# Two transformer layers with self-attention, cross-attention and MLP in fp32

A Trainium2 kernel in raw Bass, and a series of changes to it. Each change is traced through the code, then its result is given.

The kernel runs two layers over two streams of 2048 tokens: projections, self-attention, cross-attention to 77 context rows, and an MLP, each in its own block with its own SBUF and PSUM buffers. In `cross_attention` each compute engine first runs the list `start` and then, for each of four chunks of 512 tokens, walks the same list `order`; entries with `ahead` 1 prepare the next chunk, and the last chunk skips them. PE fills PSUM banks, DVE and ACT empty them, Pool normalises the softmax and computes inverse roots, and SP moves tiles by DMA. `Tally` turns a chunk number and a count into a semaphore value, and `Ring.free` makes PE wait until the event two places back in a two-bank ring has been read. The ring therefore relies on each event being issued once per chunk, in list order.

## The inputs

The reference program's inputs, by name, type and shape:

~~~text
x: float32 [2, 2048, 512]
ctx_1024: float32 [2, 77, 512]
L0_xattn_sa_wq: float32 [512, 512]
L0_xattn_sa_wk: float32 [512, 512]
L0_xattn_sa_wv: float32 [512, 512]
L0_xattn_sa_wo: float32 [512, 512]
L0_xattn_ca_wq: float32 [512, 512]
L0_xattn_ca_wk: float32 [512, 512]
L0_xattn_ca_wv: float32 [512, 512]
L0_xattn_ca_wo: float32 [512, 512]
L0_xattn_g_sa: float32 [512]
L0_xattn_b_sa: float32 [512]
L0_xattn_g_qca: float32 [512]
L0_xattn_b_qca: float32 [512]
L0_xattn_g_kca: float32 [512]
L0_xattn_b_kca: float32 [512]
L0_xattn_g_vca: float32 [512]
L0_xattn_b_vca: float32 [512]
L0_xattn_g_out: float32 [512]
L0_xattn_b_out: float32 [512]
L0_xattn_ffn_w1: float32 [2048, 512]
L0_xattn_ffn_b1: float32 [2048]
L0_xattn_ffn_w2: float32 [512, 2048]
L0_xattn_ffn_b2: float32 [512]
L1_xattn_W_qkv: float32 [1536, 512]
L1_xattn_b_qkv: float32 [1536]
L1_xattn_W_o: float32 [512, 512]
L1_xattn_b_o: float32 [512]
L1_xattn_ln_gamma: float32 [512]
L1_xattn_ln_beta: float32 [512]
~~~

## The kernel

This version passes the check below. Parts that the changes do not touch are left out, as marked.

~~~python
from contextlib import ExitStack
import concourse.bass as bass
from concourse import mybir
F32 = mybir.dt.float32
F32R = mybir.dt.float32r
ALU = mybir.AluOpType
ACT = mybir.ActivationFunctionType
AX = mybir.AxisListType
P = 128
BATCH, SEQ, D = 2, 2048, 512
CTX = 77
HEADS, DH = 16, 32
DFF = 4 * D
KC = D // P
GROUP = P // DH
CHUNK = 512
TILES = CHUNK // P
CHUNKS = SEQ // CHUNK
KT = SEQ // P
BANKS = 8
EPS = 1e-5
SCALE = float(DH) ** -0.5
STREAMS = range(BATCH)
class Tally:
    def __init__(self, sem, per, credit=False, ahead=0):
        self.sem, self.per, self.start = sem, per, per if credit else ahead
        self.given = per - ahead if credit else 0
    def at(self, it, k):
        return it * self.per + (k + self.start)
class Chain:
    def __init__(self, eng, tally, it):
        self.eng, self.tally, self.it, self.n = eng, tally, it, 0
    def link(self, ins):
        self.n += 1
        return ins.then_inc(self.tally.sem, 1)
    def settle(self, alone=None):
        value = self.tally.at(self.it, self.n)
        if alone:
            alone.wait(self.eng, self.tally.sem, value)
        else:
            self.eng.wait_ge(self.tally.sem, value)
    def end(self):
        assert self.n == self.tally.per, (self.n, self.tally.per)
class Alone:
    def __init__(self, sem):
        self.sem = sem
    def wait(self, eng, sem, value):
        eng.wait_ge(sem, value)
        eng.sem_inc(self.sem, 1)
class Ring:
    def __init__(self, banks, readers, tallies):
        self.banks, self.readers, self.tallies = banks, readers, tallies
        assert len(readers) % banks == 0
        for r, t in tallies.items():
            assert t.per == readers.count(r), (r, t.per, readers.count(r))
    def bank(self, e):
        return e % self.banks
    def free(self, it, e):
        back = e - self.banks
        r = self.readers[back]
        n = self.readers[:back % len(self.readers)].count(r) + 1 - (self.tallies[r].per if back < 0 else 0)
        return self.tallies[r].sem, self.tallies[r].at(it, n)
# ... lines 63 to 69 left out
def transposes(pe, bank, src, kc, ident):
    for t in range(TILES):
        last = pe.transpose(bank[:, t * P:(t + 1) * P], src[:, t, kc * P:(kc + 1) * P], ident)
    return last
LN_STEPS = 3 * TILES
def make_constants(nc, ctx):
    ident = ctx.enter_context(nc.sbuf_tensor("ident", [P, P], F32))
    ones = ctx.enter_context(nc.sbuf_tensor("ones", [P, DH], F32))
    minus_half = ctx.enter_context(nc.sbuf_tensor("minus_half", [P, TILES], F32))
    made = ctx.enter_context(nc.semaphore("constants_made"))
# ... lines 80 to 89 left out
    sp_alone = Alone(ctx.enter_context(nc.semaphore("sync_waits")))
    dve_alone = Alone(ctx.enter_context(nc.semaphore("vector_waits")))
    return ident, ones, minus_half, sp_alone, dve_alone
def split_weights(nc, name, jobs, raw):
    with ExitStack() as ctx:
        loaded = [ctx.enter_context(nc.semaphore(f"{name}_w_loaded{i}")) for i in range(2)]
        hi_made = ctx.enter_context(nc.semaphore(f"{name}_w_hi"))
        lo_made = ctx.enter_context(nc.semaphore(f"{name}_w_lo"))
        block = ctx.enter_context(nc.Block())
        @block.sync
        def _(sp):
            for n, (src, hi, lo) in enumerate(jobs):
                if n >= 2:
                    sp.wait_ge(lo_made, n - 1)
                sp.dma_start(raw[n % 2][:], src).then_inc(loaded[n % 2], 16)
        @block.scalar
        def _(act):
            for n, (src, hi, lo) in enumerate(jobs):
                act.wait_ge(loaded[n % 2], 16 * (n // 2 + 1))
                act.activation(hi, raw[n % 2][:], ACT.Copy).then_inc(hi_made, 1)
        @block.vector
        def _(dve):
            for n, (src, hi, lo) in enumerate(jobs):
                dve.wait_ge(hi_made, n + 1)
                dve.tensor_tensor(lo, raw[n % 2][:], hi.bitcast(F32), ALU.subtract).then_inc(lo_made, 1)
            dve.wait_ge(lo_made, len(jobs))
def rows_of(a, t=TILES):
    return a.rearrange("(t p) n -> p t n", p=P)
def load_broadcast(eng, dst, src, sem):
    return eng.dma_start(dst, src.rearrange("(a n) -> a n", a=1).to_broadcast(list(dst.shape))).then_inc(sem, 16)
def project_qkv(nc, const, x, wq, wk, wv, gain_d, bias_d, scratch):
    ident, ones, minus_half, sp_alone, dve_alone = const
    xn_d, q_hi_d, q_lo_d, k_hi_d, k_lo_d, v_d = scratch
    with ExitStack() as ctx:
        def sb(name, shape, dt=F32):
            return ctx.enter_context(nc.sbuf_tensor("a_" + name, shape, dt))
        def tally(name, per, credit=False):
            return Tally(ctx.enter_context(nc.semaphore("a_" + name)), per, credit)
# ... lines 128 to 136 left out
        psum = ctx.enter_context(nc.psum_tensor("a_psum", [P, BANKS, 512], F32))
# ... lines 138 to 143 left out
        PER_STREAM = 4 * 4
        params = ctx.enter_context(nc.semaphore("a_params"))
# ... lines 146 to 157 left out
        def event(s, j):
            return s * PER_STREAM + j
        @block.scalar
        def _(act):
# ... lines 162 to 165 left out
            with act.Fori(0, CHUNKS) as it:
                for s in STREAMS:
                    act.wait_ge(normed[s].sem, normed[s].at(it, 0))
                    act.dma_start(xin[s][:], rows_of(x[bass.ds(it * CHUNK + s * SEQ, CHUNK), :])).then_inc(loaded[s].sem, 16)
                for s in STREAMS:
                    for j in range(12):
# ... lines 172 to 186 left out
        def _(dve):
            dve.sem_inc(emptied.sem, emptied.per)
            dve.wait_ge(params, 32)
            with dve.Fori(0, CHUNKS) as it:
                chain = Chain(dve, steps, it)
                for s in STREAMS:
                    dve.wait_ge(loaded[s].sem, loaded[s].at(it, 16))
                    dve.wait_ge(stored[s]["xn"].sem, stored[s]["xn"].at(it, 0))
                    x_, y_ = xin[s], xn[s]
                    for t in range(TILES):
# ... lines 197 to 211 left out
                    for j in range(PER_STREAM):
# ... lines 213 to 222 left out
                        else:
                            if c == 0:
                                dve.wait_ge(stored[s]["v"].sem, stored[s]["v"].at(it, 0))
                            dve.wait_ge(filled.sem, filled.at(it, e + 1))
                            dve.tensor_copy(vst[s][:, c, :], psum[:, ring.bank(e), :]).then_inc(emptied.sem, 1)
# ... lines 228 to 253 left out
        def _(sp):
# ... lines 255 to 257 left out
            with sp.Fori(0, CHUNKS) as it:
                for s in STREAMS:
                    tokens = bass.ds(it * CHUNK + s * SEQ, CHUNK)
                    sp_alone.wait(sp, normed[s].sem, normed[s].at(it, 1))
                    sp.dma_start(rows_of(xn_d[tokens, :]), xn[s][:]).then_inc(stored[s]["xn"].sem, 16)
                    for part, (n, hi_d, lo_d) in enumerate((("q", q_hi_d, q_lo_d), ("k", k_hi_d, k_lo_d))):
                        sp_alone.wait(sp, emptied.sem, emptied.at(it, event(s, 4 * part + 8)))
                        for d, buf in zip((hi_d, lo_d), stage[s][n]):
                            sp.dma_start(d[:, tokens].rearrange("(c p) n -> p c n", p=P),
                                         buf[:].bitcast(F32)).then_inc(stored[s][n].sem, 16)
                    sp_alone.wait(sp, emptied.sem, emptied.at(it, event(s, 16)))
                    sp.dma_start(rows_of(v_d[tokens, :]), vst[s][:]).then_inc(stored[s]["v"].sem, 16)
            for s in STREAMS:
                for n in ("xn", "q", "k", "v"):
                    sp_alone.wait(sp, stored[s][n].sem, stored[s][n].at(CHUNKS, 0))
def self_attention(nc, const, scratch, oT_d):
    ident, ones, minus_half, sp_alone, dve_alone = const
    xn_d, q_hi_d, q_lo_d, k_hi_d, k_lo_d, v_d = scratch
    STACK = 3 * DH
    ROWS = STACK + 2
    STEPS = BATCH * CHUNKS
    GROUPS = HEADS // GROUP
    QBUF, PBUF = 4, 4
    UNITS = TILES * GROUP * CHUNKS
    ALL_UNITS = UNITS + 1
    UB, SB = 3, 3
    UNIT_BANKS, SCORE_BANKS, O_BANK, L_BANK = 0, UB, UB + SB, UB + SB + 1
    DIRECT = (2, 5, 8, 11, 14)
    ADDED = [kt for kt in range(KT) if kt not in DIRECT]
    ADDS = len(ADDED) - 1
    NO_UNITS, TURN_AT = 2, 12
    SLOTS = [4 * (kt != NO_UNITS) + (kt - 1 in DIRECT) for kt in range(KT)]
    EARLY = ALL_UNITS - sum(SLOTS[:TURN_AT + 1])
    assert sum(SLOTS) == ALL_UNITS
    SUMS_AT = sum(SLOTS[:NO_UNITS]) - 1
    with ExitStack() as ctx:
        def sb(name, shape, dt=F32):
            return ctx.enter_context(nc.sbuf_tensor("b_" + name, shape, dt))
        def tally(name, per, credit=False):
            return Tally(ctx.enter_context(nc.semaphore("b_" + name)), per, credit)
# ... lines 298 to 308 left out
        psum = ctx.enter_context(nc.psum_tensor("b_psum", [P, BANKS, 512], F32))
# ... lines 310 to 326 left out
        ones_made = ctx.enter_context(nc.semaphore("b_ones_made"))
        block = ctx.enter_context(nc.Block())
        def tokens(q):
            return (q // CHUNKS) * SEQ + (q % CHUNKS) * CHUNK
        def units_of(q, last_group):
            todo = [(q + 1, u) for u in range(EARLY, ALL_UNITS)] + [(q + 2, u) for u in range(EARLY)]
            return [(a, u) for a, u in todo if a < STEPS or not last_group]
        def same_bank_before(n):
            per = STEPS * ALL_UNITS
            return n - UB if n >= UB else max(m for m in range(per - UB, per) if m % UB == n % UB) - per
# ... lines 337 to 342 left out
            def body(it):
                for q in range(STEPS):
                    for i, kt in enumerate(ADDED):
                        if i == 0:
                            continue
                        n, total = q * KT + kt, added[q % 2][:]
                        pool.wait_ge(exped.sem, exped.at(it, GROUP * (n + 1)))
                        if i == 1:
                            pool.wait_ge(l_done.sem, l_done.at(it, q - 1))
                            before = probs[(q * KT + ADDED[0]) % PBUF][:]
                        else:
                            pool.wait_ge(adds.sem, adds.at(it, q * ADDS + i - 1))
                            before = total
                        pool.tensor_tensor(total, before, probs[n % PBUF][:], ALU.add).then_inc(adds.sem, 1)
# ... lines 357 to 360 left out
        def _(sp):
# ... lines 362 to 376 left out
            def send_rows(it, q):
                sp_alone.wait(sp, rows_made.sem, rows_made.at(it, q + 1))
                for n, row in enumerate((row_hi[q % 2], row_lo[q % 2])):
                    sp.dma_start(qst[q % QBUF][STACK + n:STACK + n + 1].bitcast(F32),
                                 row[:].bitcast(F32)).then_inc(rows_loaded[q % QBUF].sem, 16)
            def store_o(it, q):
                sp_alone.wait(sp, o_made.sem, o_made.at(it, q + 1))
                sp.dma_start(oT_d[bass.ds(it * P, P), tokens(q):tokens(q) + CHUNK], o_sb[q % 2][:]).then_inc(
                    o_stored[q % 2].sem, 16)
            def body(it, last):
                for q in range(STEPS):
                    if q == 0:
                        sp_alone.wait(sp, pv_done.sem, pv_done.at(it, 0))
                        load_k(it, 1)
                    if q == CHUNKS and not last:
                        sp_alone.wait(sp, pv_done.sem, pv_done.at(it, CHUNKS * KT))
                        load_k(it + 1, 0)
                    if q + 2 < STEPS or not last:
                        sp_alone.wait(sp, pv_done.sem, pv_done.at(it, (q - 1) * KT))
                        load_q(*((it, q + 2) if q + 2 < STEPS else (it + 1, q + 2 - STEPS)))
                    if q >= 1:
                        store_o(it, q - 1)
                    if q + 1 < STEPS:
                        send_rows(it, q + 1)
                    elif not last:
                        send_rows(it + 1, 0)
                store_o(it, STEPS - 1)
# ... lines 404 to 410 left out
            for i in range(2):
                sp_alone.wait(sp, o_stored[i].sem, o_stored[i].at(GROUPS, 0))
        @block.tensor
        def _(pe):
# ... lines 415 to 433 left out
            def body(it, last_group):
                pending = None
                for q in range(STEPS):
                    todo = iter(units_of(q, last_group))
                    def units(n):
                        for _ in range(n):
                            step, u = next(todo, (0, None))
                            if u is not None:
                                unit(it, step, u)
                    pe.wait_ge(rows_loaded[q % QBUF].sem, rows_loaded[q % QBUF].at(it, 32 * (q // QBUF + 1)))
                    for kt in range(KT):
                        one = 0 if kt == NO_UNITS else 1
                        units(one)
                        scores(it, q, kt, 0)
                        scores(it, q, kt, 1)
                        units(one)
                        scores(it, q, kt, 2)
                        units(one)
                        if pending is not None:
                            pv(it, *pending, units)
                        scores(it, q, kt, 3)
                        if kt == NO_UNITS - 1 and q >= 1:
                            sum_added(it, q - 1)
                        units(one)
                        pending = (q, kt)
                pv(it, *pending, units)
                sum_added(it, STEPS - 1)
            def scores(it, q, kt, h):
                n = (q * KT + kt) * GROUP + h
                pe.wait_ge(exped.sem, exped.at(it, n - SB + 1))
                pe.matmul(psum[:, SCORE_BANKS + n % SB, :], kst[q // CHUNKS][:, h, kt * P:(kt + 1) * P],
                          qst[q % QBUF][:, h, :], start=True, stop=True).then_inc(scored.sem, 1)
            def pv(it, q, kt, units):
                b, n = q // CHUNKS, q * KT + kt
                if kt == 0:
# ... lines 469 to 496 left out
            def copy_o(it, q):
                act.wait_ge(pv_done.sem, pv_done.at(it, (q + 1) * KT))
                act.wait_ge(o_stored[q % 2].sem, o_stored[q % 2].at(it, 16 * (q // 2)))
                act.activation(o_sb[q % 2][:], psum[:, O_BANK, :], ACT.Copy).then_inc(o_copied.sem, 1)
            def body(it):
                for q in range(STEPS):
                    for kt in range(KT):
                        n = q * KT + kt
                        act.wait_ge(pv_done.sem, pv_done.at(it, n - PBUF + 1))
                        if (kt - PBUF) % KT in ADDED:
                            step, which = (q if kt >= PBUF else q - 1), ADDED.index((kt - PBUF) % KT)
                            act.wait_ge(adds.sem, adds.at(it, step * ADDS + max(which, 1)))
                        for h in range(GROUP):
                            act.wait_ge(scored.sem, scored.at(it, GROUP * n + h + 1))
                            act.activation(probs[n % PBUF][:, h, :], psum[:, SCORE_BANKS + (GROUP * n + h) % SB, :],
                                           ACT.Exp, scale=SCALE).then_inc(exped.sem, 1)
                        if kt == 0 and q >= 1:
                            copy_o(it, q - 1)
                copy_o(it, STEPS - 1)
# ... lines 516 to 548 left out
            def body(it, last):
                for q in range(STEPS):
                    todo = units_of(q, last)
                    for step, u in todo[:SUMS_AT]:
                        unit(it, step, u)
                    if q >= 1:
                        finish_o(it, q - 1)
                    for step, u in todo[SUMS_AT:]:
                        unit(it, step, u)
                finish_o(it, STEPS - 1)
# ... lines 559 to 563 left out
def context_keys(nc, const, name, ctx_d, wk_d, wv_d, norms, biases, kblk, values):
    ident, ones, minus_half, sp_alone, dve_alone = const
    with ExitStack() as ctx:
        def sb(n, shape, dt=F32):
            return ctx.enter_context(nc.sbuf_tensor(f"{name}_{n}", shape, dt))
        def sem(n):
            return ctx.enter_context(nc.semaphore(f"{name}_{n}"))
# ... lines 571 to 579 left out
        psum = ctx.enter_context(nc.psum_tensor(f"{name}_psum", [P, BANKS, 512], F32))
        loaded, zeroed, veps_made, rstd_made = sem("loaded"), sem("zeroed"), sem("veps_made"), sem("rstd_made")
        steps, normed, filled, emptied = sem("vector_steps"), sem("normed"), sem("filled"), sem("emptied")
        LOADS = 3 + (4 if norms else 0) + (2 if biases else 0)
# ... lines 584 to 665 left out
                for k in range(KC):
                    last = pe.matmul(psum[0:CTX, KC + b, :], xT[1][:, k, b * CTX:(b + 1) * CTX], w[1][:, k, :],
                                     start=(k == 0), stop=(k == KC - 1))
                last.then_inc(filled, 1)
def attention_order(first):
    tiles = BATCH * TILES
    places = {}
    def put(slot, place, steps):
        places.setdefault((slot, place), []).extend(steps)
    def steps(kind, ahead, s, which):
        return [(kind, ahead, s, j) for j in which]
    def projected(ahead, s, t):
        return [("out0", ahead, s, t)] + ([("n2", ahead, s, t - 1)] if t else []) + [("n1", ahead, s, t)]
    if first:
        put(4, 0, [("split", 1, 0, 0)])
        put(5, 0, projected(1, 0, 0))
        put(5, 1, projected(1, 0, 1))
        put(6, 0, projected(1, 0, 2))
        put(6, 1, projected(1, 0, 3) + [("split", 1, 1, 0), ("n2", 1, 0, 3)])
        put(7, 0, steps("turn", 1, 0, (0, 1)))
        put(7, 1, steps("turn", 1, 0, (2, 3)))
        put(8, 0, steps("q", 1, 0, (0, 1)))
        put(8, 1, steps("q", 1, 0, (2, 3)))
        put(9, 0, projected(1, 1, 0))
        put(9, 1, projected(1, 1, 1))
        put(10, 0, projected(1, 1, 2))
        put(10, 1, projected(1, 1, 3) + [("n2", 1, 1, 3)])
        put(0, 0, steps("turn", 0, 1, range(KC)))
        put(1, 0, steps("q", 0, 1, (0,)))
        put(2, 0, steps("q", 0, 1, (1,)))
        put(3, 0, steps("q", 0, 1, (2,)))
        put(3, 1, steps("q", 0, 1, (3,)))
    else:
        for ahead, s, turn, q in ((0, 1, 10, (0, 0, 1, 2)), (1, 0, 4, (5, 6, 8, 9))):
            put(turn, 0, steps("turn", 1, s, (0, 1)))
            put(turn, 1, steps("turn", 1, s, (2, 3)))
            for c in range(KC):
                put(q[c], 0, steps("q", ahead, s, (c,)))
    order = []
    for i in range(tiles + 4):
        def at(kind, tile, groups=(0,)):
            return [(kind, tile, g) for g in groups] if 0 <= tile < tiles else []
        if not first and i in (2, 2 + TILES):
            order.append(("residual", (i - 2) // TILES, 0))
        order += at("soft", i - 1) + at("scores", i) + ([] if first else at("n2", i - 4))
        order += at("pT", i - 2, (0, 1)) + at("out", i - 3) + at("pT", i - 2, (2,)) + places.get((i, 0), [])
        order += at("pT", i - 2, (3,)) + at("exp", i) + places.get((i, 1), []) + at("pv", i - 2)
    return order
def cross_attention(nc, const, name, first, x_d, out_d, oT_d, wo0_d, wq_d, wo_d, vectors, q_bias_d, kblk, values):
    ident, ones, minus_half, sp_alone, dve_alone = const
    GW = GROUP * CTX
    N = BATCH * TILES
    with ExitStack() as ctx:
        def sb(n, shape, dt=F32):
            return ctx.enter_context(nc.sbuf_tensor(f"{name}_{n}", shape, dt))
        def tally(n, per, credit=False):
            return Tally(ctx.enter_context(nc.semaphore(f"{name}_{n}")), per, credit)
        weights = ([("wo0", wo0_d)] if first else []) + [("wq", wq_d), ("wo", wo_d)]
        w = {n: (sb(n + "_hi", [P, KC, D], F32R), sb(n + "_lo", [P, KC, D], F32R)) for n, _ in weights}
        vec = [sb(f"vec{i}", [P, D]) for i in range(len(vectors))]
        q_bias = None if first else sb("q_bias", [P, KC])
        oT = sb("oT", [P, KC, CHUNK]) if first else None
# ... lines 728 to 731 left out
        probs = [sb(f"probs{i}", [P, HEADS, CTX]) for i in range(3)]
        pT = sb("pT", [CTX, HEADS, P])
        o2T = [[sb(f"o2T{p}{i}", [P, KC, P], F32R) for p in ("hi", "lo")] for i in range(2)]
        y = [sb(f"y{s}", [P, TILES, D]) for s in STREAMS]
# ... lines 736 to 739 left out
        psum = ctx.enter_context(nc.psum_tensor(f"{name}_psum", [P, BANKS, 512], F32))
        RING = 2
        PREP_BANKS, ATT_BANKS, S_BANK = 0, RING, 2 * RING
        split_weights(nc, name, [(d.rearrange("(c p) n -> p c n", p=P), w[n][0][:], w[n][1][:]) for n, d in weights], qT)
        order = attention_order(first)
        prep = [(kind, s, j) for s in STREAMS for kind in (("out0",) if first else ()) + ("turn", "q")
                for j in range(4)]
        att = [e for e in order if e[0] in ("pT", "out", "pv")]
        prep_readers = "".join({"out0": "D", "turn": "D", "q": "A"}[e[0]] for e in prep)
        att_readers = "".join({"out": "D", "pv": "D", "pT": "A"}[e[0]] for e in att)
        prep_filled, att_filled = tally("prep_filled", len(prep)), tally("att_filled", len(att))
        prep_read = {r: tally(f"prep_read_{r}", prep_readers.count(r), True) for r in "DA"}
        att_read = {r: tally(f"att_read_{r}", att_readers.count(r), True) for r in "DA"}
        prep_ring, att_ring = Ring(RING, prep_readers, prep_read), Ring(RING, att_readers, att_read)
        turn_hi, pv_hi = tally("turn_hi", BATCH * KC), tally("pv_hi", N)
        def was_read(it, e):
            events, readers, read = (prep, prep_readers, prep_read) if e in prep else (att, att_readers, att_read)
            n = events.index(e)
            return read[readers[n]].sem, read[readers[n]].at(it, readers[:n + 1].count(readers[n]))
        if first:
            oT_loaded, xin_loaded = tally("oT_loaded", 16 * BATCH), tally("xin_loaded", 16 * BATCH)
            oT_hi, oT_lo = tally("oT_hi", BATCH), tally("oT_lo", BATCH)
            prep_steps = tally("prep_steps", 3 * N)
        else:
            x_loaded = [tally(f"x_loaded{s}", 16) for s in STREAMS]
            y_loaded = [tally(f"y_loaded{s}", 16) for s in STREAMS]
            residual = tally("residual", BATCH)
        veps_made, rstd_made, normed = tally("veps_made", N), tally("rstd_made", N), tally("normed", N)
        scores_filled = tally("scores_filled", N)
        scores_emptied = tally("scores_emptied", N, True)
        exped, inverted, probs_made = tally("exped", N), tally("inverted", N), tally("probs_made", N)
        att_steps = tally("att_steps", (2 if first else 5) * N)
        stored = [tally(f"stored{s}", 16, True) for s in STREAMS]
        params = ctx.enter_context(nc.semaphore(f"{name}_params"))
        N_PARAMS = len(vectors) + (0 if first else 1)
        block = ctx.enter_context(nc.Block())
        PREPARING = ("split", "out0", "turn", "q")
        start = [("split", 0, s, 0) for s in STREAMS] if first else []
        for s in STREAMS:
            if first:
                for t in range(TILES):
                    start += [("out0", 0, s, t), ("n1", 0, s, t), ("n2", 0, s, t)]
            if s == 0 or not first:
                start += [("turn", 0, s, c) for c in range(KC)]
            if s == 0:
                start += [("q", 0, s, c) for c in range(KC)]
        def is_prep(e):
            return e[0] in PREPARING or (first and e[0] in ("n1", "n2"))
        def run(eng, prepare, attend):
            for kind, _, s, j in start:
                prepare(0, kind, s, j)
            def body(it, last):
                for e in order:
                    if is_prep(e):
                        kind, ahead, s, j = e
                        if not (last and ahead):
                            prepare(it + 1 if ahead else it, kind, s, j)
                    else:
                        attend(it, *e)
            with eng.Fori(0, CHUNKS - 1) as it:
                body(it, False)
            body(CHUNKS - 1, True)
        @block.sync
        def _(sp):
            for s in STREAMS:
                sp.sem_inc(stored[s].sem, stored[s].per)
            for v, d in zip(vec, vectors):
                load_broadcast(sp, v[:], d, params)
            if not first:
                sp.dma_start(q_bias[:], q_bias_d).then_inc(params, 16)
            def tokens(it, s):
                return bass.ds(it * CHUNK + s * SEQ, CHUNK)
            def load_oT(it, s, wait=True):
                if wait:
                    sp_alone.wait(sp, oT_lo.sem, oT_lo.at(it, s))
                sp.dma_start(oT[:], oT_d[:, tokens(it, s)].rearrange("(c p) n -> p c n", p=P)).then_inc(oT_loaded.sem, 16)
            def load_xin(it, s, wait=True):
                if wait:
                    sp_alone.wait(sp, *was_read(it - 1 + s, ("out0", 1 - s, TILES - 1)))
                sp.dma_start(xin[:], rows_of(x_d[tokens(it, s), :])).then_inc(xin_loaded.sem, 16)
            def load_x(it, s, wait=True):
                if wait:
                    sp_alone.wait(sp, *was_read(it - 1, ("turn", s, KC - 1)))
                sp.dma_start(x[s][:], rows_of(x_d[tokens(it, s), :])).then_inc(x_loaded[s].sem, 16)
            def load_y(it, s):
                sp_alone.wait(sp, stored[s].sem, stored[s].at(it, 0))
                sp.dma_start(y[s][:], rows_of(x_d[tokens(it, s), :])).then_inc(y_loaded[s].sem, 16)
            def store(it, s):
                if first:
                    sp_alone.wait(sp, *was_read(it, ("out", s * TILES + TILES - 1, 0)))
                else:
                    sp_alone.wait(sp, normed.sem, normed.at(it, (s + 1) * TILES))
                sp.dma_start(rows_of(out_d[tokens(it, s), :]), y[s][:]).then_inc(stored[s].sem, 16)
            def body(it, last):
                if first and not last:
                    load_oT(it + 1, 0)
                    load_xin(it + 1, 0)
                    load_oT(it + 1, 1)
                if not first and not last:
                    load_x(it + 1, 0)
                    load_x(it + 1, 1)
                store(it, 0)
                if not last:
                    load_xin(it + 1, 1) if first else load_y(it + 1, 0)
                store(it, 1)
                if not first and not last:
                    load_y(it + 1, 1)
            for s in STREAMS:
                if first:
                    load_oT(0, s, s > 0)
                    load_xin(0, s, s > 0)
                else:
                    load_x(0, s, False)
            if not first:
                for s in STREAMS:
                    load_y(0, s)
            with sp.Fori(0, CHUNKS - 1) as it:
                body(it, False)
            body(CHUNKS - 1, True)
            for s in STREAMS:
                sp_alone.wait(sp, stored[s].sem, stored[s].at(CHUNKS, 0))
        @block.gpsimd
        def _(pool):
            def inverse_root(it, n, t):
                pool.wait_ge(veps_made.sem, veps_made.at(it, n + 1))
                pool.tensor_tensor(rstd[:, t:t + 1], veps[:, t:t + 1], minus_half[:, 0:1], ALU.pow).then_inc(
                    rstd_made.sem, 1)
            def prepare(it, kind, s, j):
                if kind == "n1":
                    inverse_root(it, s * TILES + j, j)
            def attend(it, kind, i, g):
                if kind == "soft":
                    pool.wait_ge(inverted.sem, inverted.at(it, i + 1))
                    pool.tensor_tensor(probs[i % 3][:], probs[i % 3][:],
                                       row_inv[i % 2][:].unsqueeze(2).to_broadcast([P, HEADS, CTX]),
                                       ALU.mult).then_inc(probs_made.sem, 1)
                elif kind == "residual":
                    pool.wait_ge(y_loaded[i].sem, y_loaded[i].at(it, 16))
                    pool.tensor_tensor(y[i][:], y[i][:], vec[2][:].unsqueeze(1).to_broadcast([P, TILES, D]),
                                       ALU.add).then_inc(residual.sem, 1)
                elif kind == "out" and not first:
                    inverse_root(it, i, i % TILES)
            if not first:
                pool.wait_ge(params, 16 * N_PARAMS)
            run(pool, prepare, attend)
        @block.tensor
        def _(pe):
            def prepare(it, kind, s, j):
                if kind not in ("out0", "turn", "q"):
                    return
                n = prep.index((kind, s, j))
                bank = psum[:, PREP_BANKS + prep_ring.bank(n), :]
                if j == 0:
                    if kind == "out0":
                        pe.wait_ge(oT_lo.sem, oT_lo.at(it, s + 1))
                    elif kind == "q":
                        pe.wait_ge(*was_read(it, ("turn", s, KC - 1)))
                    elif first:
                        pe.wait_ge(normed.sem, normed.at(it, (s + 1) * TILES))
                    else:
                        pe.wait_ge(x_loaded[s].sem, x_loaded[s].at(it, 16))
                pe.wait_ge(*prep_ring.free(it, n))
                if kind == "out0":
# ... lines 903 to 912 left out
            def attend(it, kind, i, g):
# ... lines 914 to 932 left out
                elif kind == "pv":
                    pe.wait_ge(*was_read(it, ("pT", i, KC - 1)))
                    for c in range(KC):
                        for h in range(GROUP):
# ... lines 937 to 939 left out
                else:
                    pe.wait_ge(*was_read(it, ("pv", i, 0)))
                    hi, lo = o2T[i % 2]
                    last = split_product(pe, bank, [
# ... lines 944 to 984 left out
        def _(dve):
# ... lines 986 to 988 left out
            def norm_begin(chain, a, t):
                chain.link(dve.bn_stats(stats[:, t, :], a))
                chain.settle(dve_alone)
                chain.link(dve.bn_aggr(mv[:, t, :], stats[:, t, :]))
                chain.settle()
                dve.tensor_scalar(veps[:, t:t + 1], mv[:, t, 1:2], EPS, None, ALU.add).then_inc(veps_made.sem, 1)
                chain.link(dve.scalar_tensor_tensor(a, a, mv[:, t, 0:1], vec[0][:], ALU.subtract, ALU.mult))
            def norm_end(chain, it, n, a, t):
                chain.settle()
                dve.wait_ge(rstd_made.sem, rstd_made.at(it, n + 1))
                dve.scalar_tensor_tensor(a, a, rstd[:, t:t + 1], vec[1][:], ALU.mult, ALU.add).then_inc(normed.sem, 1)
            def prepare(it, kind, s, j):
                tile = x[s][:, j, :]
# ... lines 1002 to 1004 left out
                elif kind in ("n1", "n2"):
                    chain = Chain(dve, prep_steps, it)
                    chain.n = 3 * (s * TILES + j) + (3 if kind == "n2" else 0)
                    if kind == "n1":
                        dve.wait_ge(*was_read(it, ("out0", s, j)))
                        norm_begin(chain, tile, j)
                    else:
# ... lines 1012 to 1016 left out
                if kind == "out0":
# ... lines 1018 to 1020 left out
                    dve.wait_ge(prep_filled.sem, prep_filled.at(it, n + 1))
                    dve.tensor_tensor(tile, bank, xin[:, j, :], ALU.add).then_inc(prep_read["D"].sem, 1)
                else:
                    dve.wait_ge(turn_hi.sem, turn_hi.at(it, s * KC + j + 1))
# ... lines 1025 to 1027 left out
            def attend(it, kind, i, g):
# ... lines 1029 to 1041 left out
                elif kind == "soft":
# ... lines 1043 to 1045 left out
                    dve.reciprocal(row_inv[i % 2][:], row_sum[i % 2][:]).then_inc(inverted.sem, 1)
                elif kind == "pv":
                    n = att.index((kind, i, g))
                    dve.wait_ge(pv_hi.sem, pv_hi.at(it, i + 1))
# ... lines 1050 to 1052 left out
                elif kind == "out":
                    n, tile = att.index((kind, i, g)), y[s][:, t, :]
                    if t == 0:
                        if first:
                            dve.wait_ge(stored[s].sem, stored[s].at(it, 0))
                        else:
                            dve.wait_ge(residual.sem, residual.at(it, s + 1))
                    dve.wait_ge(att_filled.sem, att_filled.at(it, n + 1))
                    dve.tensor_tensor(tile, psum[:, ATT_BANKS + att_ring.bank(n), :], x[s][:, t, :] if first else tile,
                                      ALU.add).then_inc(att_read["D"].sem, 1)
                    if not first:
                        dve.wait_ge(*was_read(it, (kind, i, g)))
                        norm_begin(chain, tile, t)
                    if i == N - 1:
                        chain.end()
                elif kind == "n2":
                    norm_end(chain, it, i, y[s][:, t, :], t)
            run(dve, prepare, attend)
def mlp(nc, const, x_d, out_d, w1_d, w2_d, b1_d, b2_d, gain_d, bias_d):
    ident, ones, minus_half, sp_alone, dve_alone = const
    PART = 2
    PARTS = DFF // P // PART
    RING, ACC = 4, 4
    SLOTS = range(2)
    N = BATCH * CHUNKS // 2
    with ExitStack() as ctx:
        def sb(n, shape, dt=F32):
            return ctx.enter_context(nc.sbuf_tensor(f"m_{n}", shape, dt))
        def tally(n, per, credit=False, ahead=0):
            return Tally(ctx.enter_context(nc.semaphore(f"m_{n}")), per, credit, ahead)
# ... lines 1083 to 1093 left out
        psum = ctx.enter_context(nc.psum_tensor("m_psum", [P, BANKS, 512], F32))
# ... lines 1095 to 1100 left out
        MADE = PARTS * PART
        EVENTS = MADE + KC
# ... lines 1103 to 1118 left out
        params = ctx.enter_context(nc.semaphore("m_params"))
        block = ctx.enter_context(nc.Block())
        def event(s, j):
            return s * EVENTS + j
        @block.sync
        def _(sp):
# ... lines 1125 to 1129 left out
            def load(it, s):
                sp_alone.wait(sp, stored[s].sem, stored[s].at(it, 0))
                sp.dma_start(x[s][:], rows_of(x_d[bass.ds(it * (2 * CHUNK) + s * CHUNK, CHUNK), :])).then_inc(
                    loaded[s].sem, 16)
            def body(it, last):
                for s in SLOTS:
                    if s == 0:
                        load(it, 1)
                    elif not last:
                        load(it + 1, 0)
                    sp_alone.wait(sp, out_emptied.sem, out_emptied.at(it, (s + 1) * TILES))
                    sp.dma_start(rows_of(out_d[bass.ds(it * (2 * CHUNK) + s * CHUNK, CHUNK), :]), x[s][:]).then_inc(
                        stored[s].sem, 16)
            load(0, 0)
# ... lines 1144 to 1146 left out
            for s in SLOTS:
                sp_alone.wait(sp, stored[s].sem, stored[s].at(N, 0))
        @block.gpsimd
        def _(pool):
# ... lines 1151 to 1163 left out
        def _(pe):
            def turn(it, s, j0):
                pe.wait_ge(h_made.sem, h_made.at(it, s + 1))
                for c in range(KC):
                    if j0 is not None:
                        pe.wait_ge(*ring.free(it, j0 + c))
                    transposes(pe, psum[:, ring.bank((j0 or 0) + c), :], h, c, ident[:]).then_inc(filled.sem, 1)
            def up(it, s, part):
                for m in range(PART):
# ... lines 1173 to 1192 left out
            def body(it, last):
                for s in SLOTS:
                    pe.wait_ge(d_emptied.sem, d_emptied.at(it, s * KC))
                    up(it, s, 0)
                    for part in range(1, PARTS):
                        up(it, s, part)
                        down(it, s, part - 1)
                    if s == 0 or not last:
                        turn(it, s, event(s, MADE))
                    down(it, s, PARTS - 1)
# ... lines 1203 to 1207 left out
        def _(act):
            act.sem_inc(a_emptied.sem, a_emptied.given)
            act.wait_ge(params, 64)
            def turn(it, s, j0):
                for c in range(KC):
                    act.wait_ge(filled.sem, filled.at(it, j0 + c + 1))
                    act.activation(hT[0][:, c, :], psum[:, ring.bank(j0 + c), :], ACT.Copy).then_inc(hi_made.sem, 1)
            def body(it, last):
                for s in SLOTS:
                    for j in range(MADE):
                        e, n = event(s, j), s * MADE + j
                        act.wait_ge(filled.sem, filled.at(it, e + 1))
                        act.wait_ge(hidden_made.sem, hidden_made.at(it, n - 1))
                        act.activation(relu[j % 2][:], psum[:, ring.bank(e), :], ACT.Relu,
                                       bias=b1[:, j:j + 1]).then_inc(a_emptied.sem, 1)
                    if s == 0 or not last:
                        turn(it, s, event(s, MADE))
# ... lines 1225 to 1229 left out
        def _(dve):
# ... lines 1231 to 1233 left out
            def norm(it, s, k, chain):
# ... lines 1235 to 1252 left out
                last.then_inc(h_made.sem, 1)
            def turn(it, s, j0):
                for c in range(KC):
                    dve.wait_ge(hi_made.sem, hi_made.at(it, s * KC + c + 1))
                    dve.tensor_tensor(hT[1][:, c, :], psum[:, ring.bank(j0 + c), :], hT[0][:, c, :].bitcast(F32),
                                      ALU.subtract).then_inc(d_emptied.sem, 1)
            def body(it, last):
                chain = Chain(dve, steps, it)
                for s in SLOTS:
                    for j in range(MADE):
                        n, (part, m) = s * MADE + j, divmod(j, PART)
                        if j == MADE // 2 and (s == 0 or not last):
                            norm(it, 1 - s, s + 1, chain)
                        dve.wait_ge(a_emptied.sem, a_emptied.at(it, n + 1))
                        dve.wait_ge(part_used.sem, part_used.at(it, s * PARTS + part - 1))
                        hi, lo = (a[:, m, :] for a in hidden[part % 2])
                        dve.tensor_copy(hi, relu[j % 2][:]).then_inc(split.sem, 1)
                        dve.wait_ge(split.sem, split.at(it, n + 1))
                        dve.tensor_tensor(lo, relu[j % 2][:], hi.bitcast(F32), ALU.subtract).then_inc(hidden_made.sem, 1)
                    if s == 0 or not last:
                        turn(it, s, event(s, MADE))
                    dve.wait_ge(part_used.sem, part_used.at(it, (s + 1) * PARTS))
                    dve.wait_ge(b2_added.sem, b2_added.at(it, s))
                    for t in range(TILES):
                        dve.tensor_tensor(x[s][:, t, :], psum[:, ACC + t, :], x[s][:, t, :], ALU.add).then_inc(
                            out_emptied.sem, 1)
# ... lines 1279 to 1283 left out
def two_layers(nc, t, out):
    x, context = t["x"], t["ctx_1024"]
    with ExitStack() as ctx:
        def dram(name, shape):
            return nc.dram_tensor(name, shape, F32, kind="Internal").ap()
# ... lines 1289 to 1296 left out
        with ExitStack() as held:
            kblk = held.enter_context(nc.sbuf_tensor("kblk0", [P, BATCH, KC, GROUP * CTX], F32))
            values = held.enter_context(nc.sbuf_tensor("values0", [CTX, BATCH, D], F32))
# ... lines 1300 to 1304 left out
        with ExitStack() as held:
            kblk = held.enter_context(nc.sbuf_tensor("kblk1", [P, BATCH, KC, GROUP * CTX], F32))
            values = held.enter_context(nc.sbuf_tensor("values1", [CTX, BATCH, D], F32))
# ... lines 1308 to 1310 left out
def kernel(**inputs):
# ... lines 1312 to 1314 left out
    def turned(a):
        return np.ascontiguousarray(np.asarray(a).T)
    def by_partition(a):
        return np.ascontiguousarray(np.asarray(a).reshape(-1, P).T)
# ... lines 1319 to 1339 left out
    handles = {n: nc.dram_tensor(n, a.shape, mybir.dt.from_np(a.dtype), kind="ExternalInput").ap()
               for n, a in arrays.items()}
    out = nc.dram_tensor("out", [BATCH * SEQ, D], F32, kind="ExternalOutput").ap()
# ... lines 1343 to 1346 left out
~~~

## The check

Each version is built for the chip and then run in the instruction-level simulator with its race detector on. The run must end, and the outputs must be finite and agree with the reference within bounds. A version can fail by a data race (a PSUM bank conflict among them), a semaphore race, a deadlock, NaN or inf, wrong values, a read of memory that it has not written, or a refusal by the build. The simulator fills memory that was never written with NaN and refuses most reads of bytes that still belong to an earlier tile.

## Change 1, to the kernel above

~~~diff
--- before.py
+++ after.py
@@ -675,41 +675,31 @@
     def steps(kind, ahead, s, which):
         return [(kind, ahead, s, j) for j in which]
     def projected(ahead, s, t):
-        return [("out0", ahead, s, t)] + ([("n2", ahead, s, t - 1)] if t else []) + [("n1", ahead, s, t)]
+        return [("out0", ahead, s, t), ("n1", ahead, s, t), ("n2", ahead, s, t)]
     if first:
-        put(4, 0, [("split", 1, 0, 0)])
-        put(5, 0, projected(1, 0, 0))
-        put(5, 1, projected(1, 0, 1))
-        put(6, 0, projected(1, 0, 2))
-        put(6, 1, projected(1, 0, 3) + [("split", 1, 1, 0), ("n2", 1, 0, 3)])
-        put(7, 0, steps("turn", 1, 0, (0, 1)))
-        put(7, 1, steps("turn", 1, 0, (2, 3)))
-        put(8, 0, steps("q", 1, 0, (0, 1)))
-        put(8, 1, steps("q", 1, 0, (2, 3)))
-        put(9, 0, projected(1, 1, 0))
-        put(9, 1, projected(1, 1, 1))
-        put(10, 0, projected(1, 1, 2))
-        put(10, 1, projected(1, 1, 3) + [("n2", 1, 1, 3)])
-        put(0, 0, steps("turn", 0, 1, range(KC)))
-        put(1, 0, steps("q", 0, 1, (0,)))
-        put(2, 0, steps("q", 0, 1, (1,)))
-        put(3, 0, steps("q", 0, 1, (2,)))
-        put(3, 1, steps("q", 0, 1, (3,)))
+        for ahead, s, out0, turn, q in ((0, 1, 0, 2, (3, 3)), (1, 0, 5, 7, (8, 9))):
+            for t in range(TILES):
+                put(out0 + t // 2, t % 2, projected(ahead, s, t))
+            for half in range(2):
+                put(turn, half, steps("turn", ahead, s, (2 * half, 2 * half + 1)))
+                place = half if q[0] == q[1] else 0
+                put(q[half], place, steps("q", ahead, s, (2 * half, 2 * half + 1)))
+        put(4, 1, [("split", 1, 0, 0)])
+        put(9, 1, [("split", 1, 1, 0)])
     else:
-        for ahead, s, turn, q in ((0, 1, 10, (0, 0, 1, 2)), (1, 0, 4, (5, 6, 8, 9))):
-            put(turn, 0, steps("turn", 1, s, (0, 1)))
-            put(turn, 1, steps("turn", 1, s, (2, 3)))
-            for c in range(KC):
-                put(q[c], 0, steps("q", ahead, s, (c,)))
+        for ahead, s, turn, q in ((0, 1, 1, (2, 3)), (1, 0, 8, (9, 10))):
+            for half in range(2):
+                put(turn, half, steps("turn", ahead, s, (2 * half, 2 * half + 1)))
+                put(q[half], 1, steps("q", ahead, s, (2 * half, 2 * half + 1)))
     order = []
-    for i in range(tiles + 4):
+    for i in range(tiles + 3):
         def at(kind, tile, groups=(0,)):
             return [(kind, tile, g) for g in groups] if 0 <= tile < tiles else []
         if not first and i in (2, 2 + TILES):
             order.append(("residual", (i - 2) // TILES, 0))
-        order += at("soft", i - 1) + at("scores", i) + ([] if first else at("n2", i - 4))
+        order += at("scores", i) + at("soft", i - 1) + ([] if first else at("n2", i - 4))
         order += at("pT", i - 2, (0, 1)) + at("out", i - 3) + at("pT", i - 2, (2,)) + places.get((i, 0), [])
-        order += at("pT", i - 2, (3,)) + at("exp", i) + places.get((i, 1), []) + at("pv", i - 2)
+        order += at("pT", i - 2, (3,)) + places.get((i, 1), []) + at("pv", i - 2) + at("exp", i)
     return order
 def cross_attention(nc, const, name, first, x_d, out_d, oT_d, wo0_d, wq_d, wo_d, vectors, q_bias_d, kblk, values):
     ident, ones, minus_half, sp_alone, dve_alone = const
@@ -775,14 +765,12 @@
         block = ctx.enter_context(nc.Block())
         PREPARING = ("split", "out0", "turn", "q")
         start = [("split", 0, s, 0) for s in STREAMS] if first else []
-        for s in STREAMS:
-            if first:
-                for t in range(TILES):
-                    start += [("out0", 0, s, t), ("n1", 0, s, t), ("n2", 0, s, t)]
-            if s == 0 or not first:
-                start += [("turn", 0, s, c) for c in range(KC)]
-            if s == 0:
-                start += [("q", 0, s, c) for c in range(KC)]
+        if first:
+            for t in range(TILES):
+                start += [("out0", 0, 0, t), ("n1", 0, 0, t), ("n2", 0, 0, t)]
+        start += [(kind, 0, 0, j) for kind in ("turn", "q") for j in range(KC)]
+        if first:
+            start += [("out0", 0, 1, 0), ("n1", 0, 1, 0), ("out0", 0, 1, 1), ("n2", 0, 1, 0), ("n1", 0, 1, 1)]
         def is_prep(e):
             return e[0] in PREPARING or (first and e[0] in ("n1", "n2"))
         def run(eng, prepare, attend):
~~~

The change re-places the preparation steps in `attention_order`, shortens its loop to `tiles + 3`, moves `exp` after `pv`, and rewrites `start` with part of stream 1's projection. Two things are to be checked: whether `start` and `order` together issue each stream 1 `out0`, `n1` and `n2` exactly once per chunk, and whether `order` holds every `n2` that `normed` needs for `store`.

With `first`, `start` lists `("out0", 0, 1, 0)`, `("out0", 0, 1, 1)`, their two `n1` steps and `("n2", 0, 1, 0)`. The tuple `(0, 1, 0, 2, (3, 3))` puts `projected(ahead, s, t)` for all four tiles of stream 1 into slots 0 and 1 with `ahead` 0, so chunk 0 issues those five steps twice.

`("out0", 1, 0)` is `prep` event 12, in bank 12 % 2 = 0. On the repeat PE waits for `oT_lo` 2 and for `prep_ring.free(it, n)`. Event 10 is a `q`, so that is `prep_read["A"]` at 8 + 3 = 11. The first issue needed both values, so both are already met. DVE's read of the first fill counts in `prep_read["D"]`, which neither names. PE writes bank 0 unordered with that DVE read.

Without `first`, `range(tiles + 3)` ends at slot 10, so `at("n2", i - 4)` stops at tile 6. `store(0, 1)` waits for `normed` 8 and chunk 0 gives 7. This second fault lies in the later block; the `first` block meets its own in slot 0 of its first chunk.

Verdict: it fails with a data race.

Result: the version failed with a data race.

~~~text
PsumBankConflict: PSUM bank conflict (core 0): PE WRITE(d_psum) and the earlier DVE READ(d_psum) both use PSUM bank 0, partitions 0-31, and nothing orders them: the earlier instruction is DVE instruction #2548 and engine PE is only synchronized with DVE instructions through #2547. Two engines may not access one 2048-byte PSUM bank within the same 32-partition quadrant at the same time, reads included and whether or not their bytes overlap (here partitions 0-127 on DVE and 0-127 on PE): the bank is one single-ported RAM per partition and the hardware does not arbitrate. On trn2 the NEFF runs to completion and NRT reports TRAINIUM_NC_ERROR_TYPE_PSUM_COLLISION (NRT_EXEC_COMPLETED_WITH_ERR, code 1004), a colliding read can return corrupted data and a colliding Activation or DVE write is mostly dropped; measured for every pairing of a PE write, an Activation read or write and a DVE read or write in one block, clean across quadrants and across banks. Order the two with a semaphore wait, or put them on different banks. (neuron-cc's scheduler fences such pairs, in a pass concourse does not run; Tile serializes the accesses to each PSUM bank.)
[cut]
~~~

## Change 2, to the kernel above

~~~diff
--- before.py
+++ after.py
@@ -1063,10 +1063,9 @@
                     if not first:
                         dve.wait_ge(*was_read(it, (kind, i, g)))
                         norm_begin(chain, tile, t)
+                        norm_end(chain, it, i, tile, t)
                     if i == N - 1:
                         chain.end()
-                elif kind == "n2":
-                    norm_end(chain, it, i, y[s][:, t, :], t)
             run(dve, prepare, attend)
 def mlp(nc, const, x_d, out_d, w1_d, w2_d, b1_d, b2_d, gain_d, bias_d):
     ident, ones, minus_half, sp_alone, dve_alone = const
~~~

The change calls `norm_end` directly after `norm_begin` in the vector engine's `out` step and drops its `n2` branch. Two things are to be checked: whether Pool can reach `inverse_root` for the tile without needing vector work that follows `norm_end`, and whether `chain.settle()` in `norm_end` still waits for a count of `att_steps` that covers the last write of `norm_begin`.

`("out", i, 0)` stands in slot i + 3, and Pool and DVE walk the same `order`. Ahead of it Pool has `soft` steps through tile i + 2 and the stream's `residual`. `soft` waits for `inverted`, which DVE raises in its own `soft` step, earlier in the list than `out`. `residual` waits for `y_loaded`, whose load waits for `stored[s].at(it, 0)`, a store of the previous chunk or the credit. `inverse_root` then waits for `veps_made` at i + 1, which `norm_begin` raises on its `tensor_scalar`. So Pool raises `rstd_made` to i + 1 with DVE still inside `norm_end`, and no Pool wait points past it.

`norm_begin` links three instructions: `bn_stats`, `bn_aggr` and the `scalar_tensor_tensor` that writes `a`. `link` adds 1 to `chain.n` and 1 to `att_steps` each time. `settle` comes straight after the third, so its value includes that write, and the in-place multiply starts on finished data. `norm_end` links nothing, so `chain.end()` sees an unchanged total, and `normed` still rises by 8 per chunk for `store`.

Verdict: it passes the check.

Result: the version passed the check.

## Change 3, on top of change 2

This one passes the check and is taken as given; some later changes start from it.

~~~diff
--- before.py
+++ after.py
@@ -675,34 +675,24 @@
     def steps(kind, ahead, s, which):
         return [(kind, ahead, s, j) for j in which]
     def projected(ahead, s, t):
-        return [("out0", ahead, s, t)] + ([("n2", ahead, s, t - 1)] if t else []) + [("n1", ahead, s, t)]
+        return [("out0", ahead, s, t), ("n1", ahead, s, t), ("n2", ahead, s, t)]
     if first:
-        put(4, 0, [("split", 1, 0, 0)])
-        put(5, 0, projected(1, 0, 0))
-        put(5, 1, projected(1, 0, 1))
-        put(6, 0, projected(1, 0, 2))
-        put(6, 1, projected(1, 0, 3) + [("split", 1, 1, 0), ("n2", 1, 0, 3)])
-        put(7, 0, steps("turn", 1, 0, (0, 1)))
-        put(7, 1, steps("turn", 1, 0, (2, 3)))
-        put(8, 0, steps("q", 1, 0, (0, 1)))
-        put(8, 1, steps("q", 1, 0, (2, 3)))
-        put(9, 0, projected(1, 1, 0))
-        put(9, 1, projected(1, 1, 1))
-        put(10, 0, projected(1, 1, 2))
-        put(10, 1, projected(1, 1, 3) + [("n2", 1, 1, 3)])
-        put(0, 0, steps("turn", 0, 1, range(KC)))
-        put(1, 0, steps("q", 0, 1, (0,)))
-        put(2, 0, steps("q", 0, 1, (1,)))
-        put(3, 0, steps("q", 0, 1, (2,)))
-        put(3, 1, steps("q", 0, 1, (3,)))
+        for ahead, s, out0, turn, q in ((0, 1, 0, 2, (3, 3)), (1, 0, 5, 7, (8, 9))):
+            for t in range(TILES):
+                put(out0 + t // 2, t % 2, projected(ahead, s, t))
+            for half in range(2):
+                put(turn, half, steps("turn", ahead, s, (2 * half, 2 * half + 1)))
+                place = half if q[0] == q[1] else 0
+                put(q[half], place, steps("q", ahead, s, (2 * half, 2 * half + 1)))
+        put(4, 1, [("split", 1, 0, 0)])
+        put(9, 1, [("split", 1, 1, 0)])
     else:
-        for ahead, s, turn, q in ((0, 1, 10, (0, 0, 1, 2)), (1, 0, 4, (5, 6, 8, 9))):
-            put(turn, 0, steps("turn", 1, s, (0, 1)))
-            put(turn, 1, steps("turn", 1, s, (2, 3)))
-            for c in range(KC):
-                put(q[c], 0, steps("q", ahead, s, (c,)))
+        for ahead, s, turn, q in ((0, 1, 1, (2, 3)), (1, 0, 8, (9, 10))):
+            for half in range(2):
+                put(turn, half, steps("turn", ahead, s, (2 * half, 2 * half + 1)))
+                put(q[half], 1, steps("q", ahead, s, (2 * half, 2 * half + 1)))
     order = []
-    for i in range(tiles + 4):
+    for i in range(tiles + 3):
         def at(kind, tile, groups=(0,)):
             return [(kind, tile, g) for g in groups] if 0 <= tile < tiles else []
         if not first and i in (2, 2 + TILES):
@@ -762,7 +752,6 @@
             prep_steps = tally("prep_steps", 3 * N)
         else:
             x_loaded = [tally(f"x_loaded{s}", 16) for s in STREAMS]
-            y_loaded = [tally(f"y_loaded{s}", 16) for s in STREAMS]
             residual = tally("residual", BATCH)
         veps_made, rstd_made, normed = tally("veps_made", N), tally("rstd_made", N), tally("normed", N)
         scores_filled = tally("scores_filled", N)
@@ -775,14 +764,10 @@
         block = ctx.enter_context(nc.Block())
         PREPARING = ("split", "out0", "turn", "q")
         start = [("split", 0, s, 0) for s in STREAMS] if first else []
-        for s in STREAMS:
-            if first:
-                for t in range(TILES):
-                    start += [("out0", 0, s, t), ("n1", 0, s, t), ("n2", 0, s, t)]
-            if s == 0 or not first:
-                start += [("turn", 0, s, c) for c in range(KC)]
-            if s == 0:
-                start += [("q", 0, s, c) for c in range(KC)]
+        for kind in ("out0",) if first else ():
+            for t in range(TILES):
+                start += [("out0", 0, 0, t), ("n1", 0, 0, t), ("n2", 0, 0, t)]
+        start += [(kind, 0, 0, j) for kind in ("turn", "q") for j in range(KC)]
         def is_prep(e):
             return e[0] in PREPARING or (first and e[0] in ("n1", "n2"))
         def run(eng, prepare, attend):
@@ -820,10 +805,8 @@
             def load_x(it, s, wait=True):
                 if wait:
                     sp_alone.wait(sp, *was_read(it - 1, ("turn", s, KC - 1)))
+                    sp_alone.wait(sp, residual.sem, residual.at(it - 1, s + 1))
                 sp.dma_start(x[s][:], rows_of(x_d[tokens(it, s), :])).then_inc(x_loaded[s].sem, 16)
-            def load_y(it, s):
-                sp_alone.wait(sp, stored[s].sem, stored[s].at(it, 0))
-                sp.dma_start(y[s][:], rows_of(x_d[tokens(it, s), :])).then_inc(y_loaded[s].sem, 16)
             def store(it, s):
                 if first:
                     sp_alone.wait(sp, *was_read(it, ("out", s * TILES + TILES - 1, 0)))
@@ -837,22 +820,16 @@
                     load_oT(it + 1, 1)
                 if not first and not last:
                     load_x(it + 1, 0)
-                    load_x(it + 1, 1)
                 store(it, 0)
                 if not last:
-                    load_xin(it + 1, 1) if first else load_y(it + 1, 0)
+                    load_xin(it + 1, 1) if first else load_x(it + 1, 1)
                 store(it, 1)
-                if not first and not last:
-                    load_y(it + 1, 1)
             for s in STREAMS:
                 if first:
                     load_oT(0, s, s > 0)
                     load_xin(0, s, s > 0)
                 else:
                     load_x(0, s, False)
-            if not first:
-                for s in STREAMS:
-                    load_y(0, s)
             with sp.Fori(0, CHUNKS - 1) as it:
                 body(it, False)
             body(CHUNKS - 1, True)
@@ -874,8 +851,9 @@
                                        row_inv[i % 2][:].unsqueeze(2).to_broadcast([P, HEADS, CTX]),
                                        ALU.mult).then_inc(probs_made.sem, 1)
                 elif kind == "residual":
-                    pool.wait_ge(y_loaded[i].sem, y_loaded[i].at(it, 16))
-                    pool.tensor_tensor(y[i][:], y[i][:], vec[2][:].unsqueeze(1).to_broadcast([P, TILES, D]),
+                    pool.wait_ge(x_loaded[i].sem, x_loaded[i].at(it, 16))
+                    pool.wait_ge(stored[i].sem, stored[i].at(it, 0))
+                    pool.tensor_tensor(y[i][:], x[i][:], vec[2][:].unsqueeze(1).to_broadcast([P, TILES, D]),
                                        ALU.add).then_inc(residual.sem, 1)
                 elif kind == "out" and not first:
                     inverse_root(it, i, i % TILES)
~~~

## Change 4, on top of change 3

~~~diff
--- before.py
+++ after.py
@@ -697,9 +697,9 @@
             return [(kind, tile, g) for g in groups] if 0 <= tile < tiles else []
         if not first and i in (2, 2 + TILES):
             order.append(("residual", (i - 2) // TILES, 0))
-        order += at("soft", i - 1) + at("scores", i) + ([] if first else at("n2", i - 4))
-        order += at("pT", i - 2, (0, 1)) + at("out", i - 3) + at("pT", i - 2, (2,)) + places.get((i, 0), [])
-        order += at("pT", i - 2, (3,)) + at("exp", i) + places.get((i, 1), []) + at("pv", i - 2)
+        order += at("scores", i) + at("soft", i - 1) + at("pT", i - 2, (0, 1)) + places.get((i, 0), [])
+        order += at("pT", i - 2, (2, 3)) + at("exp", i) + at("out", i - 3) + places.get((i, 1), [])
+        order += at("pv", i - 2)
     return order
 def cross_attention(nc, const, name, first, x_d, out_d, oT_d, wo0_d, wq_d, wo_d, vectors, q_bias_d, kblk, values):
     ident, ones, minus_half, sp_alone, dve_alone = const
~~~

The change reorders each slot of `attention_order`, placing `out` after all four `pT` groups and `exp`, and dropping the `at("n2", i - 4)` entries. Two things are to be checked: whether `out` reads each tile of `x[s]` before the next chunk's `out0` overwrites it, and whether every engine's waits on `att_ring` banks are met by steps that come earlier in the new order.

With `first`, `out` for tile t of stream 0 reads `x[0][:, t, :]` in slot t + 3. The next chunk's `out0` writes the four tiles at places (5, 0), (5, 1), (6, 0) and (6, 1). Tiles 0, 1 and 2 are read in slots 3, 4 and 5, each at least a slot earlier. Tile 3 is read and overwritten in slot 6, where `at("out", i - 3)` stands ahead of `places.get((i, 1), [])`. Stream 1 is read in slots 7 to 10 and overwritten in slots 0 and 1 of the next chunk. Both instructions are DVE's, and its `out0` step first waits for `was_read(it - 1, ("out", s * TILES + j, 0))`, the read of that tile.

`att` is filtered from `order`, so event numbers follow the new order: 48 per chunk, 16 read by DVE. A full slot holds four `pT`, `out`, `pv`. The first two `pT` wait for the previous slot's `out` and `pv`, the next two for the first two `pT`, `out` and `pv` for the last two. Event 0 wraps to 16 * it + 15 of `att_read["D"]`, covered by credit in chunk 0. PE's `out` also waits for `pv` of its tile, one slot earlier. All point back.

Verdict: it passes the check.

Result: the version passed the check.

## Change 5, on top of change 3

~~~diff
--- before.py
+++ after.py
@@ -697,9 +697,9 @@
             return [(kind, tile, g) for g in groups] if 0 <= tile < tiles else []
         if not first and i in (2, 2 + TILES):
             order.append(("residual", (i - 2) // TILES, 0))
-        order += at("soft", i - 1) + at("scores", i) + ([] if first else at("n2", i - 4))
-        order += at("pT", i - 2, (0, 1)) + at("out", i - 3) + at("pT", i - 2, (2,)) + places.get((i, 0), [])
-        order += at("pT", i - 2, (3,)) + at("exp", i) + places.get((i, 1), []) + at("pv", i - 2)
+        order += at("scores", i) + at("soft", i - 1) + at("pT", i - 2, (0, 1)) + places.get((i, 0), [])
+        order += at("pT", i - 2, (2, 3)) + at("exp", i) + at("out", i - 3) + places.get((i, 1), [])
+        order += at("pv", i - 2)
     return order
 def cross_attention(nc, const, name, first, x_d, out_d, oT_d, wo0_d, wq_d, wo_d, vectors, q_bias_d, kblk, values):
     ident, ones, minus_half, sp_alone, dve_alone = const
@@ -764,10 +764,14 @@
         block = ctx.enter_context(nc.Block())
         PREPARING = ("split", "out0", "turn", "q")
         start = [("split", 0, s, 0) for s in STREAMS] if first else []
-        for kind in ("out0",) if first else ():
-            for t in range(TILES):
-                start += [("out0", 0, 0, t), ("n1", 0, 0, t), ("n2", 0, 0, t)]
-        start += [(kind, 0, 0, j) for kind in ("turn", "q") for j in range(KC)]
+        for s in STREAMS:
+            if first:
+                for t in range(TILES):
+                    start += [("out0", 0, s, t), ("n1", 0, s, t), ("n2", 0, s, t)]
+            if s == 0 or not first:
+                start += [("turn", 0, s, c) for c in range(KC)]
+            if s == 0:
+                start += [("q", 0, s, c) for c in range(KC)]
         def is_prep(e):
             return e[0] in PREPARING or (first and e[0] in ("n1", "n2"))
         def run(eng, prepare, attend):
~~~

The change reorders each slot of `attention_order`, placing `out` after `exp`, and makes `start` prepare stream 1 as well: its projection when `first`, its `turn` otherwise. Two things are to be checked: whether `out` reads each tile of `x[s]` before a later `out0` overwrites it, and whether `start` and `order` together issue each stream 1 `prep` event exactly once per chunk.

With `first`, DVE's `out` reads `x[0]` tile t in slot t + 3, and the next chunk's `out0` writes the tiles at (5, 0), (5, 1), (6, 0) and (6, 1). Tile 3 shares slot 6, with `out` ahead of `places.get((i, 1), [])`. Stream 1 is read in slots 7 to 10, ahead of the next chunk's slots 0 and 1. These reads come first.

`start` now issues `("out0", 0, 1, t)` for all four tiles, `prep` events 12 to 15, while slots 0 and 1 still hold them with `ahead` 0. Chunk 0 issues them twice. Events 12 and 14 share bank 0. PE fills 14 after `prep_read["D"]` reaches 16 + 9 = 25, DVE's read of event 12. The repeated 12 waits for `prep_read["A"]` 8 + 3 = 11, met before its first issue. DVE reaches event 14 only after `n1` and `n2` of tiles 0 and 1, the latter waiting for Pool's `rstd_made`. No count of that read holds PE, so PE's repeated matmuls write bank 0 unordered with DVE's read of tile 2.

Without `first`, stream 1's `turn` is doubled too, in the later block.

Verdict: it fails with a data race.

Result: the version failed with a data race.

~~~text
PsumBankConflict: PSUM bank conflict (core 0): DVE READ(d_psum) and the earlier PE WRITE(d_psum) both use PSUM bank 0, partitions 0-31, and nothing orders them: the earlier instruction is PE instruction #8527 and engine DVE is only synchronized with PE instructions through #8508. Two engines may not access one 2048-byte PSUM bank within the same 32-partition quadrant at the same time, reads included and whether or not their bytes overlap (here partitions 0-127 on PE and 0-127 on DVE): the bank is one single-ported RAM per partition and the hardware does not arbitrate. On trn2 the NEFF runs to completion and NRT reports TRAINIUM_NC_ERROR_TYPE_PSUM_COLLISION (NRT_EXEC_COMPLETED_WITH_ERR, code 1004), a colliding read can return corrupted data and a colliding Activation or DVE write is mostly dropped; measured for every pairing of a PE write, an Activation read or write and a DVE read or write in one block, clean across quadrants and across banks. Order the two with a semaphore wait, or put them on different banks. (neuron-cc's scheduler fences such pairs, in a pass concourse does not run; Tile serializes the accesses to each PSUM bank.)
[cut]
~~~

## Change 6, on top of change 2

~~~diff
--- before.py
+++ after.py
@@ -677,7 +677,15 @@
     def projected(ahead, s, t):
         return [("out0", ahead, s, t)] + ([("n2", ahead, s, t - 1)] if t else []) + [("n1", ahead, s, t)]
     if first:
-        put(4, 0, [("split", 1, 0, 0)])
+        put(10, 0, projected(1, 1, 0))
+        put(10, 1, projected(1, 1, 1))
+        put(0, 1, projected(0, 1, 2))
+        put(1, 1, projected(0, 1, 3) + [("n2", 0, 1, 3)])
+        put(2, 0, steps("turn", 0, 1, (0, 1)))
+        put(2, 1, steps("turn", 0, 1, (2, 3)))
+        put(3, 0, steps("q", 0, 1, (0, 1)))
+        put(3, 1, steps("q", 0, 1, (2, 3)))
+        put(4, 1, [("split", 1, 0, 0)])
         put(5, 0, projected(1, 0, 0))
         put(5, 1, projected(1, 0, 1))
         put(6, 0, projected(1, 0, 2))
@@ -685,31 +693,22 @@
         put(7, 0, steps("turn", 1, 0, (0, 1)))
         put(7, 1, steps("turn", 1, 0, (2, 3)))
         put(8, 0, steps("q", 1, 0, (0, 1)))
-        put(8, 1, steps("q", 1, 0, (2, 3)))
-        put(9, 0, projected(1, 1, 0))
-        put(9, 1, projected(1, 1, 1))
-        put(10, 0, projected(1, 1, 2))
-        put(10, 1, projected(1, 1, 3) + [("n2", 1, 1, 3)])
-        put(0, 0, steps("turn", 0, 1, range(KC)))
-        put(1, 0, steps("q", 0, 1, (0,)))
-        put(2, 0, steps("q", 0, 1, (1,)))
-        put(3, 0, steps("q", 0, 1, (2,)))
-        put(3, 1, steps("q", 0, 1, (3,)))
+        put(9, 0, steps("q", 1, 0, (2, 3)))
     else:
-        for ahead, s, turn, q in ((0, 1, 10, (0, 0, 1, 2)), (1, 0, 4, (5, 6, 8, 9))):
-            put(turn, 0, steps("turn", 1, s, (0, 1)))
-            put(turn, 1, steps("turn", 1, s, (2, 3)))
+        for ahead, s, turn, q in ((0, 1, 0, (0, 1, 2, 3)), (1, 0, 4, (5, 6, 8, 9))):
+            put(turn, 0, steps("turn", ahead, s, (0, 1)))
+            put(turn, 1, steps("turn", ahead, s, (2, 3)))
             for c in range(KC):
-                put(q[c], 0, steps("q", ahead, s, (c,)))
+                put(q[c], 1, steps("q", ahead, s, (c,)))
     order = []
     for i in range(tiles + 4):
         def at(kind, tile, groups=(0,)):
             return [(kind, tile, g) for g in groups] if 0 <= tile < tiles else []
         if not first and i in (2, 2 + TILES):
             order.append(("residual", (i - 2) // TILES, 0))
-        order += at("soft", i - 1) + at("scores", i) + ([] if first else at("n2", i - 4))
+        order += at("scores", i) + at("soft", i - 1) + ([] if first else at("n2", i - 4))
         order += at("pT", i - 2, (0, 1)) + at("out", i - 3) + at("pT", i - 2, (2,)) + places.get((i, 0), [])
-        order += at("pT", i - 2, (3,)) + at("exp", i) + places.get((i, 1), []) + at("pv", i - 2)
+        order += at("pT", i - 2, (3,)) + places.get((i, 1), []) + at("pv", i - 2) + at("exp", i)
     return order
 def cross_attention(nc, const, name, first, x_d, out_d, oT_d, wo0_d, wq_d, wo_d, vectors, q_bias_d, kblk, values):
     ident, ones, minus_half, sp_alone, dve_alone = const
@@ -775,14 +774,12 @@
         block = ctx.enter_context(nc.Block())
         PREPARING = ("split", "out0", "turn", "q")
         start = [("split", 0, s, 0) for s in STREAMS] if first else []
-        for s in STREAMS:
-            if first:
-                for t in range(TILES):
-                    start += [("out0", 0, s, t), ("n1", 0, s, t), ("n2", 0, s, t)]
-            if s == 0 or not first:
-                start += [("turn", 0, s, c) for c in range(KC)]
-            if s == 0:
-                start += [("q", 0, s, c) for c in range(KC)]
+        if first:
+            for t in range(TILES):
+                start += [("out0", 0, 0, t), ("n1", 0, 0, t), ("n2", 0, 0, t)]
+        start += [(kind, 0, 0, j) for kind in ("turn", "q") for j in range(KC)]
+        if first:
+            start += [("out0", 0, 1, 0), ("n1", 0, 1, 0), ("out0", 0, 1, 1), ("n2", 0, 1, 0), ("n1", 0, 1, 1)]
         def is_prep(e):
             return e[0] in PREPARING or (first and e[0] in ("n1", "n2"))
         def run(eng, prepare, attend):
@@ -874,8 +871,9 @@
                                        row_inv[i % 2][:].unsqueeze(2).to_broadcast([P, HEADS, CTX]),
                                        ALU.mult).then_inc(probs_made.sem, 1)
                 elif kind == "residual":
-                    pool.wait_ge(y_loaded[i].sem, y_loaded[i].at(it, 16))
-                    pool.tensor_tensor(y[i][:], y[i][:], vec[2][:].unsqueeze(1).to_broadcast([P, TILES, D]),
+                    pool.wait_ge(x_loaded[i].sem, x_loaded[i].at(it, 16))
+                    pool.wait_ge(stored[i].sem, stored[i].at(it, 0))
+                    pool.tensor_tensor(y[i][:], x[i][:], vec[2][:].unsqueeze(1).to_broadcast([P, TILES, D]),
                                        ALU.add).then_inc(residual.sem, 1)
                 elif kind == "out" and not first:
                     inverse_root(it, i, i % TILES)
~~~

The change spreads stream 1's preparation over `start`, slot 10 and the next chunk's first slots, reorders each slot, and makes `residual` read `x[i]`. Two things are to be checked: whether stream 1's `out0`, `n1` and `n2` each occur once per chunk in count order, and whether `load_x` and `load_y` are ordered against `residual`'s read of `x[i]` and write of `y[i]`.

Chunk 0 takes stream 1's `out0` and `n1` for tiles 0 and 1, and `n2` for tile 0, from `start`. Slot 0 adds `out0` 2, `n2` 1, `n1` 2; slot 1 adds `out0` 3, `n2` 2, `n1` 3, `n2` 3. Slot 10 repeats the five steps of `start` with `ahead` 1 for the next chunk, and the last `body` skips them. Events 12 and 13 follow the `q` steps of slots 8 and 9, and 14 and 15 precede slot 2's `turn`. Each occurs once, in count order.

Without `first`, SP issues `load_x(1, 0)` once `prep_read["D"]` reaches 8 + 4 = 12, after stream 0's four `turn` steps in `start`. Pool reads `x[0]` in slot 2, behind `soft` of tile 0, having waited for `x_loaded[0]` 16. `load_x` has no wait on `residual`, so the load that raises the count to 32 is unordered with this read.

`load_y(0, 0)` and Pool's write of `y[0]` both start from `stored[0]` 16, unordered too. One Pool instruction holds both faults; its read of `x[0]` precedes its write.

Verdict: it fails with a data race.

Result: the version failed with a data race.

~~~text
RaceCondition: Single-core race (core 0)
READ(g_x0) without proper synchronization with prior op WRITE(g_x0) that updates g_x_loaded0 to 32, but this READ only waited on g_x_loaded0 >= 16. The prior op is SDMA packets on HWDGE queue of SP (qSPDynamicHW) engines 0,1,2,3,4,5,6,7,8,9,10,11,12,13,14,15 (#354 on engine 0).
Prior Instruction I-24042 :  SP DMACopy out=[dt.float32@g_x0_set:[[2048, 128], [512, 4], [1, 512]], R64[SP_bcreg0_lo:SP_bcreg0_hi]] in=[dt.float32@mlp_scratch_set:R[SP_tmp_24040][[512, 128], [65536, 4], [1, 512]], R64[SP_bcreg0_lo:SP_bcreg0_hi]] queue=qSPDynamicHW mode=Copy oob_is_err=True cce_op=AluOpType.bypass single_packet=False ant_dge_precooked=True  update:S[g_x_loaded0]+=16
[cut]
~~~
